# A change to a kernel

A Trainium2 kernel in raw Bass. Each change is traced through the code before it is run; then its result is given, and at the end why.

## The inputs

The reference program's inputs, by name, type and shape:

~~~text
L0_attn_x: float32 [8, 512, 128]
L0_attn_Wq: float32 [128, 1024]
L0_attn_Wk: float32 [128, 1024]
L0_attn_Wv: float32 [128, 1024]
L0_attn_pre_proj: float32 [16, 16]
L0_attn_post_proj: float32 [16, 16]
L0_attn_mem_k: float32 [16, 16, 64]
L0_attn_mem_v: float32 [16, 16, 64]
L0_attn_Wo: float32 [1024, 128]
L0_attn_bo: float32 [128]
L0_ffn_W1: float32 [8, 128, 256]
L0_ffn_b1: float32 [8, 256]
L0_ffn_W3: float32 [8, 128, 256]
L0_ffn_b3: float32 [8, 256]
L0_ffn_W2: float32 [8, 256, 128]
L0_ffn_b2: float32 [8, 128]
L0_ffn_Wg: float32 [128, 8]
L0_ffn_bg: float32 [8]
L0_ffn_Wf: float32 [128, 128]
L0_ffn_bf: float32 [128]
L1_attn_norm_w: float32 [128]
L1_attn_norm_b: float32 [128]
L1_attn_qkv_w: float32 [384, 128]
L1_attn_qkv_b: float32 [384]
L1_attn_proj_w: float32 [128, 128]
L1_attn_proj_b: float32 [128]
L1_ffn_Wr: float32 [128, 8]
L1_ffn_W1: float32 [8, 128, 512]
L1_ffn_b1: float32 [8, 512]
L1_ffn_W2: float32 [8, 512, 128]
L1_ffn_b2: float32 [8, 128]
~~~

## The kernel

This version passes the check below. Parts that the changes do not touch are left out, as marked.

~~~python
import itertools
from contextlib import ExitStack
import numpy as np
import concourse.bass as bass
from concourse import mybir
F32 = mybir.dt.float32
F32R = mybir.dt.float32r
U32 = mybir.dt.uint32
BF16 = mybir.dt.bfloat16
ALU = mybir.AluOpType
ACT = mybir.ActivationFunctionType
AX = mybir.AxisListType
P = 128
B, T, C = 8, 512, 128
NT = T // P
H, DH, NM = 16, 64, 16
HC = H * DH // P
NIT = H // 2
E0, HID0 = 8, 256
E1, HID1 = 8, 512
HM1 = HID1 // P
CAP = int(T / E1 * 1.25)
ROWS_E = B * CAP
NS = ROWS_E // P
HALF = ROWS_E // 2
SLOTS = E1 * ROWS_E
THROWN = 8192.0
PICKS = 2 * NT
EPS = 1e-5
MASKED = -3.3895313892515355e38
KEYS = NM + T
UNITS = 2 * NT
BLOCKS = B * NT
# ... lines 34 to 38 left out
KEEP_AT = (0, 144, 416, 816, 1344)
TURN_AT = (0, 128, 384, 768, 1280)
PARTS = ((0, 0), (0, 1), (1, 0))
assert C == P and NS * P == ROWS_E and E1 == B and TILES0 % NT == 0
class Signal:
    def __init__(self, sem, per_row, preset=0):
        self.sem, self.per_row, self.preset = sem, per_row, preset
    def at(self, b, n):
        return b * self.per_row + (n + self.preset)
def build(nc, x, Wq, Wk, Wv, pre, post, mem_k, mem_v, Wo, bo, W1, b1, W3, b3, W2, b2, Wg, bg, Wf, bf,
          norm_w, norm_b, qkv_w, qkv_b, proj_w, proj_b, Wr, V1, c1, V2, c2, out, x0_slots, y0_slots, x_slots, y_slots):
    with ExitStack() as ctx:
        def sb(name, shape, dt=F32):
            return ctx.enter_context(nc.sbuf_tensor(name, shape, dt))
        def ps(name, shape):
            return ctx.enter_context(nc.psum_tensor(name, shape, F32))
        def sem(name):
            return ctx.enter_context(nc.semaphore(name))
# ... lines 57 to 79 left out
        before = sb("before", [P, P], BF16)
# ... lines 81 to 102 left out
        def v1_hl(e, w):
            return w13_hl[:, (e + 4) % E1, w, :]
# ... lines 105 to 157 left out
        def flat(a):
            return a[:, :, :].rearrange("p a n -> p (a n)")
# ... lines 160 to 243 left out
        def sig(name, per_row, preset=0):
            return Signal(sem(name), per_row, preset)
        def sig0(name, preset=0):
            return Signal(sem(name), 0, preset)
# ... lines 248 to 357 left out
        def bank(i):
            return sc[:, i, :]
        mbs = [mb[:, :], bank(4)]
        def score_slot(u):
            t = u % NT
            n = NM + P * (t + 1)
            if n > 512:
                return sc[:, 0:2, :].rearrange("p a n -> p (a n)")[:, 512 - NM - 256:512 - NM - 256 + n], n
            return bank(2 + t)[:, 0:n], n
        def keep_slot(a, u):
            return a[:, KEEP_AT[u % NT]:KEEP_AT[u % NT + 1]]
        def turn_slot(a, u):
            return a[:, TURN_AT[u % NT]:TURN_AT[u % NT + 1]]
        def entry(name, it):
            if name == "keys0":
                return 4 * it + 1 if it == 0 else 4 * it
            if name == "values1":
                return 4 * it + 5 if it < NIT - 1 else 4 * it + 4
            return 4 * it + {"keys1": 2, "values0": 3}[name]
        def misc_done(b, it, name):
            return misc_ready.sem, misc_ready.at(b, entry(name, it))
        def misc_left(b, it, name):
            return misc_free.sem, misc_free.at(b, entry(name, it))
        SCATTER_AT = ((6, 2), (6, 3), (6, 5), (6, 6), (6, 7), (7, 0), (7, 2), (7, 3))
        G_COPIED, R_COPIED, SU_COPIES, SU_BIASES = 2, 3, 9, 10
        N_M, N_N, N_S, N_V, N_B = 4, 14, 15, 2, 4
        @block.sync
        def _(sp):
            def row(a):
                return a.rearrange("(a n) -> a n", a=1)
            def column(a):
                return a.rearrange("(p a) -> p a", a=1)
            def heads_by_half(a, half):
                return a.rearrange("(c two) k -> two c k", two=2)[half:half + 1].to_broadcast([DH, HC, H])
# ... lines 392 to 441 left out
            def store_y0(q):
                sp.wait_ge(y0_ready, q + 1)
                sp.dma_start(y0_slots[q * T:(q + 1) * T].rearrange("(s p) c -> p s c", p=P),
                             y0_sb[q % 2].rearrange("p (s c) -> p s c", c=C)).then_inc(y0_stored[q % 2], 16)
# ... lines 446 to 454 left out
            def keep_xn1(b):
                sp.wait_ge(xn1_ready.sem, xn1_ready.at(b - 1, 1))
                sp.dma_start(xn_all[:, bass.ds(b - 1, 1), :].rearrange("p o n -> p (o n)"), flat(xn1)
                             ).then_inc(xn1_kept.sem, 16)
            def next_xn(b):
                sp.wait_ge(xnT_ps.sem, xnT_ps.at(b, 1))
                sp.dma_start(flat(xn), xn_all[:, bass.ds(b + 1, 1), :].rearrange("p o n -> p (o n)")
                             ).then_inc(xn_loaded.sem, 16)
# ... lines 463 to 475 left out
            def store_y(e):
                sp.wait_ge(y_ready.sem, e + 1)
                sp.dma_start(y_slots[e * ROWS_E:(e + 1) * ROWS_E].rearrange("(s p) c -> p s c", p=P), y_sb[e % 2]
                             ).then_inc(y_stored[e % 2], 16)
# ... lines 480 to 497 left out
        def _(pool):
# ... lines 499 to 551 left out
            def y0_bias(q):
                pool.wait_ge(y0_copied, q + 1)
                for j in range(NT):
                    e = pool.value_load(tile_e[0:1, NT * q + j:NT * q + j + 1], min_val=0, max_val=E0 - 1)
                    y = y0_sb[q % 2][:, j * C:(j + 1) * C]
                    ins = pool.tensor_tensor(y, y, b2f_b[:, bass.ds(e, 1), :].rearrange("p o c -> p (o c)"), ALU.add)
                ins.then_inc(y0_ready, 1)
# ... lines 559 to 570 left out
            def split(dst, src):
                n = next(casts)
                pool.tensor_copy(dst[0], src).then_inc(cast_done, 1)
                pool.wait_ge(cast_done, n)
                return pool.tensor_tensor(dst[1], src, dst[0], ALU.subtract)
            def split_m(it, k):
                split([mt_hl[:, it, k, w, :] for w in range(2)], mt_all[:, it, k, :]).then_inc(mt_split, 1)
            def split_v1(e):
                split([v1_hl(e, w) for w in range(2)], v1[e]).then_inc(v1_split.sem, 1)
            def next_g(it, k):
                pool.tensor_copy(k_hl[:, :, k, 0:NM], g_hl[:, it % NIT, k, :, :]).then_inc(g_ready[k].sem, 1)
# ... lines 582 to 595 left out
                def each(a):
                    return a.unsqueeze(1).to_broadcast([P, 2, NT, E1])
                def as_picks(i):
                    return picked[:, i, :, :].rearrange("p (k t) e -> p k t e", k=2)
# ... lines 600 to 633 left out
            def scatter(n):
                pool.indirect_dma_start(
                    out=x_slots, out_offset=bass.IndirectOffsetOnAxis(ap=put_at[:, n:n + 1], axis=0),
                    in_=xn1[:, n % NT, :], in_offset=None, bounds_check=SLOTS - 1, oob_is_err=False
                    ).then_inc(scattered.sem, 16)
            def root(b):
                pool.wait_ge(var_ready.sem, var_ready.at(b - 1, 1))
                pool.tensor_tensor(rstd[:, 0:NT], veps[:, 0:NT], neghalf[:, 0:NT], ALU.pow).then_inc(rstd_ready.sem, 1)
            def normalise(b, n, u):
# ... lines 643 to 653 left out
                pool.tensor_scalar(attn_mem[:, t, 2 * (it % NIT) + head // NT, :], src[:, 0:NM],
                                   rden[:, t:t + 1], 1.0, ALU.mult, ALU.mult).then_inc(mem_kept.sem, 1)
            def row(b, tail, last=False):
                def norm(it, u):
                    v = it * UNITS + u
                    normalise(b, v + 1, v)
                def gather0(n):
                    pool.indirect_dma_start(
                        out=y0_pick[:, n // NT, n % NT, :], out_offset=None, in_=y0_slots,
                        in_offset=bass.IndirectOffsetOnAxis(ap=put0[:, n:n + 1], axis=0)).then_inc(y0_taken.sem, 16)
                routing = picks(b) if tail else None
                for it in range(NIT):
                    for u in range(UNITS):
                        if it or u or tail:
                            norm(it, u - 1)
                        if not tail and it + 1 < NIT and u in (2, 5):
                            split_m(it + 1, int(u == 5))
                        if last and 1 <= it <= 4 and u == 5:
                            if it == 1:
                                pool.wait_ge(v_in, 16 * (2 * E1 + 1))
                            split_v1(it - 1)
                        if u == 0:
                            pool.wait_ge(sc_ready.sem, sc_ready.at(b, it * UNITS))
                            pool.nop(nofuse=True)
                            next_g(it, 1)
                        if u == 4:
                            pool.wait_ge(sc_ready.sem, sc_ready.at(b, it * UNITS + 4))
                            pool.nop(nofuse=True)
                            next_g(it + 1, 0)
                        if it == 0 and u == 7:
                            if tail:
                                pool.wait_ge(z0_ready.sem, z0_ready.at(b - 1, 1))
                            pool.nop(nofuse=True)
                            pool.tensor_copy(put0[:, :], take0[:, bass.ds(b, 1), :].rearrange("p o n -> p (o n)"))
                            pool.drain()
                        if 1 <= it <= 4 and u in (3, 6):
                            gather0(2 * (it - 1) + (u == 6))
                        if tail and it == 1 and u == 2:
                            root(b)
                        if tail and (it, u) in ((5, 5), (5, 6), (5, 7), (6, 0), (6, 1)):
                            next(routing)
                        if tail and (it, u) in SCATTER_AT:
                            scatter(SCATTER_AT.index((it, u)))
            row(0, False)
# ... lines 698 to 724 left out
        def _(act):
            def copied(dst, src, stage, scale=1.0):
                act.wait_ge(su_pe, stage)
                act.activation(dst, src, ACT.Copy, scale=scale).then_inc(su_act, 1)
            def folds(first, dst):
                with act.Fori(0, 2) as i:
                    for j in range(2):
                        act.wait_ge(chunk_read.sem, (2 * HC) * i + ((first + j + 2) * HC))
                        act.activation(dst[:, bass.ds(4 * i + 2 * j, 2), :, :].rearrange("p a k c -> p (a k c)"),
                                       bank(j), ACT.Copy).then_inc(fold_copied.sem, 1)
# ... lines 735 to 752 left out
            copied(g_all[:, :, :, :].rearrange("p a k m -> p (a k m)"), bank(3)[:, 0:H * NM], G_COPIED)
            folds(4, n_all)
            copied(r_all[:, :, :].rearrange("p a c -> p (a c)"), bank(2)[:, 0:2 * C], R_COPIED)
            act.wait_ge(routed0, 1)
            for q, src in enumerate((mb[:, :], bank(4), bank(0), bank(1))):
                copied(w2f[:, 2 * q:2 * q + 2, :, :].rearrange("p e m c -> p (e m c)"), src, 4 + q, scale=0.5)
            for q, src in enumerate((bank(3), sa[:, :])):
                copied(b2f_b[:, 4 * q:4 * q + 4, :].rearrange("p e c -> p (e c)"), src, 8 + q)
            def high0(q):
                act.wait_ge(xg0_turned, q + 1)
                if q >= 2:
                    act.wait_ge(up0_ps, 2 * (q - 1))
                act.activation(x0T_hl[q % 2][0], tr[:, :], ACT.Copy).then_inc(x0T_high, 1)
            def tanh0(d):
                act.wait_ge(hu0_ready, d + 1)
                if d >= 2:
                    act.wait_ge(hh0T_ps, d - 1)
                act.activation(hh0[d % 2], hu0[d % 2], ACT.Tanh, scale=0.5).then_inc(th0_ready, 1)
            def turned0(d):
                act.wait_ge(hh0T_ps, d + 1)
                if d >= 2:
                    act.wait_ge(y0_ps, d - 1)
                act.activation(hh0T[d % 2], sa[:, :], ACT.Copy).then_inc(hh0T_ready, 1)
            def y0_out(q):
                act.wait_ge(y0_ps, 2 * q + 2)
                if q >= 2:
                    act.wait_ge(y0_stored[q % 2], 16 * (q // 2))
                act.activation(y0_sb[q % 2], mbs[q % 2], ACT.Copy).then_inc(y0_copied, 1)
            high0(0)
            for d in range(DUOS0 + 3):
                if d % 2 == 0 and d // 2 + 1 < GROUPS0:
                    high0(d // 2 + 1)
                if 1 <= d <= DUOS0:
                    tanh0(d - 1)
                if 2 <= d < DUOS0 + 2:
                    turned0(d - 2)
                if d >= 4 and d % 2 == 0:
                    y0_out(d // 2 - 2)
            def evacuate(b, it, name, dst):
                act.wait_ge(*misc_done(b, it, name))
                return act.activation(dst, mb[:, :], ACT.Copy)
            def x_turned(b):
                act.wait_ge(xnT_ps.sem, xnT_ps.at(b, 1))
                act.activation(xnT[:, :], mb[:, :], ACT.Copy).then_inc(xnT_ready.sem, 1)
            def x_highs(b):
                act.wait_ge(xnT_ready.sem, xnT_ready.at(b, 1))
                act.wait_ge(sc_ready.sem, sc_ready.at(b, 0))
                act.activation(x_hl[:, 0, :], xnT[:, :], ACT.Copy).then_inc(x_high.sem, 1)
            def keys(b, it, k):
                evacuate(b, it, f"keys{k}", k_hl[:, 0, k, NM:KEYS]).then_inc(key_high.sem, 1)
            def exps(b, n, u):
                t = u % NT
                src, w = score_slot(u)
                act.wait_ge(nmax_ready.sem, nmax_ready.at(b, n))
                act.activation(keep_slot(ex, u), src, ACT.Exp, bias=nmax[:, t:t + 1]).then_inc(exp_done.sem, 1)
            def turned(b, n, u):
                t = u % NT
                act.wait_ge(tr_ready.sem, tr_ready.at(b, n))
                act.wait_ge(av_done.sem, av_done.at(b, n - 4))
                act.activation(turn_slot(attnT, u), tr[:, 0:P * (t + 1)], ACT.Copy).then_inc(attnT_ready.sem, 1)
            def mem_turned(b, g):
                act.wait_ge(memT_ps.sem, memT_ps.at(b, g + 1))
                act.activation(memT[:, :], mb[:, :], ACT.Copy).then_inc(memT_ready.sem, 1)
            def row_tail(b):
                act.wait_ge(z0_ready.sem, z0_ready.at(b - 1, 1))
                act.activation(sg[:, :, :], facc[:, :, :], ACT.Tanh, scale=0.5).then_inc(gate_tanh.sem, 1)
                yield
                mem_turned(b - 1, 1)
                yield
                act.wait_ge(xn1T_ps.sem, xn1T_ps.at(b - 1, 1))
                act.activation(xn1T[:, :], mb[:, :], ACT.Copy).then_inc(xn1T_ready.sem, 1)
                yield
                act.wait_ge(logit_ready.sem, logit_ready.at(b - 1, 1))
                act.activation(pr1[:, :, :], lg1[:, :, :], ACT.Exp).then_inc(gexp_done.sem, 1)
                yield
                act.wait_ge(pos_ps.sem, pos_ps.at(b - 1, 1))
                act.activation(pos[:, :, :].rearrange("p t e -> p (t e)"), mb[:, 0:NT * E1], ACT.Copy
                               ).then_inc(pos_ready.sem, 1)
                yield
            ACT_TAIL = {(0, 1): 1, (0, 2): 1, (2, 2): 1, (3, 6): 1, (5, 2): 1}
            def row(b, tail, last=False):
                rest = row_tail(b) if tail else None
                if tail:
                    turned(b, -2, -3)
                keys(b, 0, 0)
                if tail:
                    turned(b, -1, -2)
                for it in range(NIT):
                    for u in range(UNITS):
                        v = it * UNITS + u
                        if it == NIT - 1 and u == 7 and not last:
                            x_highs(b + 1)
                        exps(b, v + 1, v)
                        if it == 0 and u < 3:
                            if u == 0 and tail:
                                turned(b, 0, -1)
                        else:
                            turned(b, v - 2, v - 3)
                        if u == 0:
                            keys(b, it, 1)
                        if u == 1 or u == 6:
                            k = int(u == 6)
                            act.wait_ge(av_done.sem, av_done.at(b, it * UNITS + (k - 1) * NT))
                            evacuate(b, it, f"values{k}", wv[:, :, k, :]).then_inc(misc_free.sem, 1)
                            if it == NIT - 1 and u == 6 and not last:
                                x_turned(b + 1)
                        if u == 4 and it + 1 < NIT:
                            keys(b, it + 1, 0)
                        if it == 4 and u == 3:
                            mem_turned(b, 0)
                        if tail:
                            for _ in range(ACT_TAIL.get((it, u), 0)):
                                next(rest)
            x_turned(0)
            x_highs(0)
            row(0, False)
            with act.Fori(1, B - 1) as b:
                row(b, True)
            row(B - 1, True, last=True)
            for u in (-3, -2, -1):
                turned(B, u + 1, u)
            for _ in row_tail(B):
                pass
            def high(e):
                act.wait_ge(xg_turned.sem, e + 1)
                if e >= 2:
                    act.wait_ge(up_ps.sem, HM1 * (e - 1))
                act.activation(xT_hl[e % 2][0][:, 0:T], tr[:, :], ACT.Copy)
                act.activation(xT_hl[e % 2][0][:, T:ROWS_E], sa[:, 0:P], ACT.Copy).then_inc(xT_ready.sem, 1)
            def relu(e, m):
                act.wait_ge(up_ps.sem, HM1 * e + m + 1)
                if e >= 2:
                    act.wait_ge(down_ps.sem, e - 1)
                act.activation(hid[e % 2][m].rearrange("p (h n) -> p h n", h=2), sc[:, 2 * (m % 2):2 * (m % 2) + 2, 0:HALF],
                               ACT.Relu, bias=c1c[:, e, m:m + 1]).then_inc(up_act.sem, 1)
            high(0)
            for e in range(E1):
                relu(e, 0)
                if e + 1 < E1:
                    high(e + 1)
                relu(e, 2)
            def hnorm(r):
                act.wait_ge(hn_ready.sem, r + 1)
                act.wait_ge(hT_ps.sem, r + 1)
                act.activation(hnT[r % 2], bank(0), ACT.Copy).then_inc(hT_ready.sem, 1)
            hnorm(0)
            for r in range(B + 1):
                if r < B:
                    act.wait_ge(v_ps.sem, r + 1)
                    act.activation(vT[r % 2], bank(1), ACT.Identity, bias=v_bias[:, 0:1]).then_inc(vT_ready.sem, 1)
                    act.wait_ge(cmax_ready.sem, r + 1)
                    act.activation(cw[:, r % 2, :], tr[:, 0:C], ACT.Exp, bias=cmax[:, r % 2:r % 2 + 1], scale=float(1.0 / np.sqrt(T))
                                   ).then_inc(cexp_done.sem, 1)
                    if r + 1 < B:
                        hnorm(r + 1)
                if r:
                    act.wait_ge(z_ready.sem, r)
                    act.activation(zg, z, ACT.Tanh, scale=0.5).then_inc(z_tanh.sem, 1)
                if r < B:
                    act.wait_ge(cwT_ps.sem, r + 1)
                    act.activation(cwT[:, r % 2, :], sa[:, 0:C], ACT.Copy).then_inc(cwT_ready.sem, 1)
                    act.wait_ge(aT_ps.sem, r + 1)
                    act.activation(aT[r % 2], bank(2), ACT.Copy).then_inc(aT_ready.sem, 1)
        @block.vector
        def _(dve):
            for s in (chunk_read, fold_copied):
                dve.memset(den[:, 0:1], 0.0).then_inc(s.sem, s.preset)
                dve.drain()
            for i in range(2):
                blocks = range(16 * i, 16 * i + 16)
                half = slice(16 * i, 16 * i + 16)
                dve.wait_ge(x_in[i], 16)
                for t in blocks:
                    dve.bn_stats(stats[:, t, :], xn_all[:, t // NT, (t % NT) * C:(t % NT + 1) * C])
                dve.drain()
                for t in blocks:
                    dve.bn_aggr(mv[:, t, :], stats[:, t, :])
                dve.drain()
                dve.tensor_scalar(veps[:, half], mv[:, half, 1], EPS, None, ALU.add).then_inc(var0_ready, 1)
            for t in range(BLOCKS):
                if t % 16 == 0:
                    dve.wait_ge(rstd0_ready, t // 16 + 1)
                xb = xn_all[:, t // NT, (t % NT) * C:(t % NT + 1) * C]
                ins = dve.tensor_scalar(xb, xb, mv[:, t, 0:1], rstd[:, t:t + 1], ALU.subtract, ALU.mult)
                if t % NT == NT - 1:
                    ins.then_inc(xn0_ready, 1)
            def top2(pr, lg, rank, red_, a, b_, ties, n, exps):
                dve.drain()
                dve.tensor_reduce(red_, lg, AX.X, ALU.max)
                dve.drain()
                dve.tensor_tensor(lg, lg, red_.unsqueeze(2).to_broadcast([P, n, E0]), ALU.subtract).then_inc(exps[0], 1)
                dve.wait_ge(exps[1], exps[2])
                dve.tensor_reduce(red_, pr, AX.X, ALU.add)
                dve.drain()
                dve.reciprocal(red_, red_)
                dve.drain()
                dve.tensor_tensor(pr, pr, red_.unsqueeze(2).to_broadcast([P, n, E0]), ALU.mult)
                dve.drain()
                other = pr.unsqueeze(2).to_broadcast([P, n, E0, E0])
                own = pr.unsqueeze(3).to_broadcast([P, n, E0, E0])
                dve.tensor_tensor(a, other, own, ALU.is_gt)
                dve.tensor_tensor(b_, other, own, ALU.is_equal)
                dve.drain()
                dve.tensor_tensor(b_, b_, ties.unsqueeze(1).to_broadcast([P, n, E0, E0]), ALU.mult)
                dve.drain()
                dve.tensor_tensor(a, a, b_, ALU.add)
                dve.drain()
                dve.tensor_reduce(rank, a, AX.X, ALU.add)
                dve.drain()
            dve.wait_ge(loaded_v, 16 * N_V)
            dve.wait_ge(consts, 1)
            for i in range(2):
                half = slice(16 * i, 16 * i + 16)
# ... lines 966 to 971 left out
            def by_block(i, k):
                return ids0[:, i, k * BLOCKS:(k + 1) * BLOCKS]
            def weigh(k):
                if k == 0:
                    dve.tensor_scalar(pk0, rank0, 0.5, None, ALU.is_lt)
                else:
                    dve.tensor_scalar(pk0, rank0, 1.0, None, ALU.is_equal)
                dve.drain()
                dve.tensor_tensor(pm0, pk0, pr0, ALU.mult)
                dve.drain()
                dve.tensor_reduce(by_block(0, k), pm0, AX.X, ALU.add)
                dve.drain()
# ... lines 984 to 1022 left out
            def scale_chunks(first, src, col):
                with dve.Fori(0, 2) as i:
                    for j in range(2):
                        for c in range(HC):
                            dve.wait_ge(chunk_read.sem, (2 * HC) * i + ((first + j) * HC + c + 1))
                            dve.nop(nofuse=True)
                            dve.tensor_tensor(scaled[:, c, :, :], src[:, c, :].unsqueeze(1).to_broadcast([P, 4, C]),
                                              col[:, c, bass.ds(8 * i + 4 * j, 4)].unsqueeze(2).to_broadcast([P, 4, C]),
                                              ALU.mult).then_inc(chunk_ready, 1)
# ... lines 1032 to 1051 left out
            def low0(q):
                dve.wait_ge(x0T_high, q + 1)
                dve.tensor_tensor(x0T_hl[q % 2][1], tr[:, :], x0T_hl[q % 2][0], ALU.subtract).then_inc(x0T_low, 1)
            def hidden0(d):
                dve.wait_ge(up0_ps, d + 1)
                if d >= 2:
                    dve.wait_ge(hu0_ready, d - 1)
                for j in range(2):
                    e = dve.value_load(tile_e[0:1, 2 * d + j:2 * d + j + 1], min_val=0, max_val=E0 - 1)
                    ins = dve.tensor_tensor(hb0[d % 2][:, j, :], bank(2 * (d % 2) + j),
                                            b13_b[:, bass.ds(e, 1), :].rearrange("p o n -> p (o n)"), ALU.add)
                ins.then_inc(hb0_ready, 1)
            def silu0(d):
                dve.wait_ge(th0_ready, d + 1)
                dve.scalar_tensor_tensor(out=hh0[d % 2], in0=hh0[d % 2], scalar=1.0, in1=hu0[d % 2],
                                         op0=ALU.add, op1=ALU.mult).then_inc(hh0_ready, 1)
# ... lines 1068 to 1077 left out
            def x_lows(b):
                dve.wait_ge(x_high.sem, x_high.at(b, 1))
                dve.tensor_tensor(x_hl[:, 1, :], xnT[:, :], x_hl[:, 0, :], ALU.subtract).then_inc(x_low.sem, 1)
            def keys_low(b, it, k):
                dve.wait_ge(key_high.sem, key_high.at(b, 2 * it + k + 1))
                dve.nop(nofuse=True)
                dve.tensor_tensor(k_hl[:, 1, k, NM:KEYS], mb[:, :], k_hl[:, 0, k, NM:KEYS], ALU.subtract
                                  ).then_inc(misc_free.sem, 1)
            def top(b, n, u):
                t = u % NT
                src, w = score_slot(u)
                dve.wait_ge(sc_ready.sem, sc_ready.at(b, n))
                dve.nop(nofuse=True)
                dve.max(top8[:, t, :], src).then_inc(top_done.sem, 1)
                dve.wait_ge(top_done.sem, top_done.at(b, n))
                dve.tensor_scalar(nmax[:, t:t + 1], top8[:, t, 0:1], -1.0, None, ALU.mult
                                  ).then_inc(nmax_ready.sem, 1)
            def keep(b, n, u):
                t = u % NT
                src, w = score_slot(u)
                dve.wait_ge(exp_done.sem, exp_done.at(b, n))
                dve.wait_ge(mem_kept.sem, mem_kept.at(b, n - 4))
                dve.scalar_tensor_tensor(out=keep_slot(kept, u), in0=src, scalar=top8[:, t, 7:8],
                                         in1=keep_slot(ex, u), op0=ALU.is_ge, op1=ALU.mult,
                                         accum_out=den[:, t:t + 1]).then_inc(kept_ready.sem, 1)
                dve.wait_ge(kept_ready.sem, kept_ready.at(b, n))
                dve.reciprocal(rden[:, t:t + 1], den[:, t:t + 1]).then_inc(rden_ready.sem, 1)
            def row_tail(b):
                r = b - 1
                dve.wait_ge(y0_taken.sem, y0_taken.at(r, 16 * PICKS))
                for t in range(NT):
                    dve.scalar_tensor_tensor(out=facc[:, t, :], in0=y0_pick[:, 0, t, :], scalar=p0_pick[:, bass.ds(r, 1), t],
                                             in1=bf_b[:, :], op0=ALU.mult, op1=ALU.add)
                yield
                dve.drain()
                for t in range(NT):
                    ins = dve.scalar_tensor_tensor(out=facc[:, t, :], in0=y0_pick[:, 1, t, :],
                                                   scalar=p0_pick[:, bass.ds(r, 1), NT + t],
                                                   in1=facc[:, t, :], op0=ALU.mult, op1=ALU.add)
                ins.then_inc(z0_ready.sem, 1)
                yield
                dve.wait_ge(gate_tanh.sem, gate_tanh.at(r, 1))
                dve.scalar_tensor_tensor(out=sg[:, :, :], in0=sg[:, :, :], scalar=1.0, in1=facc[:, :, :], op0=ALU.add, op1=ALU.mult)
                yield
                dve.drain()
                dve.wait_ge(s0_ready.sem, s0_ready.at(r, 1))
                dve.scalar_tensor_tensor(out=sg[:, :, :], in0=sg[:, :, :], scalar=0.5,
                                         in1=sa[:, :].rearrange("p (t c) -> p t c", t=NT),
                                         op0=ALU.mult, op1=ALU.mult).then_inc(sa_read.sem, 1)
                yield
                x1 = x1_all[:, bass.ds(r, 1), :].rearrange("p o n -> p (o n)")
                dve.drain()
                dve.tensor_tensor(x1, flat(sg), x1, ALU.add)
                yield
                dve.drain()
                for t in range(NT):
                    dve.bn_stats(stats[:, t, :], x1_all[:, bass.ds(r, 1), t * C:(t + 1) * C].rearrange("p o n -> p (o n)"))
                yield
                dve.drain()
                for t in range(NT):
                    dve.bn_aggr(mv[:, t, :], stats[:, t, :])
                dve.drain()
                dve.tensor_scalar(veps[:, 0:NT], mv[:, 0:NT, 1], EPS, None, ALU.add).then_inc(var_ready.sem, 1)
                yield
                dve.wait_ge(rstd_ready.sem, rstd_ready.at(r, 1))
                for t in range(NT):
                    ins = dve.tensor_scalar(xn1[:, t, :], x1_all[:, bass.ds(r, 1), t * C:(t + 1) * C].rearrange("p o n -> p (o n)"),
                                            mv[:, t, 0:1], rstd[:, t:t + 1], ALU.subtract, ALU.mult)
                ins.then_inc(xn1_ready.sem, 1)
                yield
                dve.wait_ge(logit_ps.sem, logit_ps.at(r, 1))
                dve.tensor_copy(lg1[:, :, :], mb[:, 0:NT * E1].rearrange("p (t e) -> p t e", t=NT)
                                ).then_inc(lg1_read.sem, 1)
                dve.drain()
                dve.tensor_reduce(red[:, 0:NT], lg1[:, :, :], AX.X, ALU.max)
                dve.drain()
                dve.tensor_tensor(lg1[:, :, :], lg1[:, :, :], red[:, 0:NT].unsqueeze(2).to_broadcast([P, NT, E1]),
                                  ALU.subtract).then_inc(logit_ready.sem, 1)
                yield
                dve.wait_ge(gexp_done.sem, gexp_done.at(r, 1))
                dve.tensor_reduce(red[:, 0:NT], pr1[:, :, :], AX.X, ALU.add)
                dve.drain()
                dve.reciprocal(red[:, 0:NT], red[:, 0:NT])
                yield
                dve.drain()
                dve.tensor_tensor(pr1[:, :, :], pr1[:, :, :], red[:, 0:NT].unsqueeze(2).to_broadcast([P, NT, E1]), ALU.mult)
                yield
                dve.drain()
                other = pr1[:, :, :].unsqueeze(2).to_broadcast([P, NT, E1, E1])
                own = pr1[:, :, :].unsqueeze(3).to_broadcast([P, NT, E1, E1])
                dve.tensor_tensor(cmpa[:, :, :, :], other, own, ALU.is_gt)
                dve.tensor_tensor(cmpb[:, :, :, :], other, own, ALU.is_equal)
                yield
                dve.drain()
                dve.tensor_tensor(cmpb[:, :, :, :], cmpb[:, :, :, :],
                                  ties1[:, :, :].unsqueeze(1).to_broadcast([P, NT, E1, E1]), ALU.mult)
                yield
                dve.drain()
                dve.tensor_tensor(cmpa[:, :, :, :], cmpa[:, :, :, :], cmpb[:, :, :, :], ALU.add)
                yield
                dve.drain()
                dve.tensor_reduce(rank1[:, :, :], cmpa[:, :, :, :], AX.X, ALU.add)
                dve.drain()
                dve.tensor_scalar(chosen[:, :, :], rank1[:, :, :], 1.5, None, ALU.is_lt).then_inc(chosen_ready.sem, 1)
                yield
                dve.wait_ge(scattered.sem, scattered.at(r, 16 * PICKS))
                dve.wait_ge(xn1_kept.sem, xn1_kept.at(r, 16))
                yield
            DVE_TAIL = {(0, 0): 1, (0, 1): 1, (0, 2): 1, (0, 3): 1, (0, 5): 1, (0, 7): 1, (1, 0): 1, (1, 3): 1,
                        (3, 3): 1, (3, 7): 1, (4, 0): 1, (4, 1): 1, (4, 2): 1, (4, 4): 1, (4, 6): 1, (7, 7): 1}
            def row(b, tail, last=False):
                rest = row_tail(b) if tail else None
                if tail:
                    keep(b, 0, -1)
                keys_low(b, 0, 0)
                for it in range(NIT):
                    for u in range(UNITS):
                        v = it * UNITS + u
                        top(b, v + 1, v)
                        if it == NIT - 1 and u == 7 and not last:
                            x_lows(b + 1)
                        if v:
                            keep(b, v, v - 1)
                        if u == 1:
                            keys_low(b, it, 1)
                        if u == 5 and it + 1 < NIT:
                            keys_low(b, it + 1, 0)
                        if tail:
                            for _ in range(DVE_TAIL.get((it, u), 0)):
                                next(rest)
            dve.wait_ge(x1_in, 16)
            x_lows(0)
            row(0, False)
            with dve.Fori(1, B - 1) as b:
                row(b, True)
            row(B - 1, True, last=True)
            keep(B, 0, -1)
            for _ in row_tail(B):
                pass
            def stats1(r):
                for t in range(NT):
                    dve.bn_stats(stats[:, (r % 2) * NT + t, :], xn_all[:, r, t * C:(t + 1) * C])
                dve.drain()
                for t in range(NT):
                    dve.bn_aggr(mv1[:, r, t, :], stats[:, (r % 2) * NT + t, :])
                dve.drain()
                dve.tensor_scalar(veps1[:, r, :], mv1[:, r, :, 1], EPS, None, ALU.add).then_inc(var1_ready.sem, 1)
            def low(e):
                dve.wait_ge(xT_ready.sem, e + 1)
                dve.tensor_tensor(xT_hl[e % 2][1][:, 0:T], tr[:, :], xT_hl[e % 2][0][:, 0:T], ALU.subtract)
                dve.tensor_tensor(xT_hl[e % 2][1][:, T:ROWS_E], sa[:, 0:P], xT_hl[e % 2][0][:, T:ROWS_E], ALU.subtract
                                  ).then_inc(xT_low.sem, 1)
            def relu(e, m):
                dve.wait_ge(up_ps.sem, HM1 * e + m + 1)
                if e >= 2:
                    dve.wait_ge(down_ps.sem, e - 1)
                dve.tensor_scalar(hid[e % 2][m].rearrange("p (h n) -> p h n", h=2), sc[:, 2 * (m % 2):2 * (m % 2) + 2, 0:HALF],
                                  c1c[:, e, m:m + 1], 0.0, ALU.add, ALU.max).then_inc(up_dve.sem, 1)
            def y_of(e):
                dve.wait_ge(down_ps.sem, e + 1)
                if e >= 2:
                    dve.wait_ge(y_stored[e % 2], 16 * (e // 2))
                c2_e = c2_b[:, e, :].unsqueeze(1)
                dve.tensor_tensor(y_sb[e % 2][:, 0:NT, :], mbs[0].rearrange("p (s c) -> p s c", c=C),
                                  c2_e.to_broadcast([P, NT, C]), ALU.add)
                dve.tensor_tensor(y_sb[e % 2][:, NT:NS, :], mbs[1][:, 0:C].rearrange("p (s c) -> p s c", c=C),
                                  c2_e.to_broadcast([P, NS - NT, C]), ALU.add).then_inc(y_ready.sem, 1)
            dve.wait_ge(xn1_kept.sem, xn1_kept.at(B, 0))
            dve.wait_ge(v_in, 16 * (2 * E1 + 1))
            stats1(0)
            low(0)
            for e in range(E1):
                relu(e, 1)
                if e:
                    y_of(e - 1)
                if e + 1 < E1:
                    low(e + 1)
                    stats1(e + 1)
                relu(e, 3)
            def hnorm(r):
                dve.wait_ge(rstd1_ready.sem, r + 1)
                if r >= 2:
                    dve.wait_ge(hT_ps.sem, r - 1)
                for t in range(NT):
                    ins = dve.tensor_scalar(hn[r % 2][:, t, :], xn_all[:, r, t * C:(t + 1) * C], mv1[:, r, t, 0:1],
                                            rstd1[:, r, t:t + 1], ALU.subtract, ALU.mult)
                ins.then_inc(hn_ready.sem, 1)
            hnorm(0)
            y_of(E1 - 1)
            for r in range(B + 1):
                last = r - 1
                if r < B:
                    dve.wait_ge(qk_ps.sem, r + 1)
                    for j in range(2):
                        ins = dve.tensor_tensor(
                            qk[r % 2][:, 2 * j:2 * j + 2, :, :].rearrange("p t a c -> p t (a c)"),
                            mbs[j].rearrange("p (t n) -> p t n", t=2),
                            qk_bias[:, :, :].rearrange("p a c -> p (a c)").unsqueeze(1).to_broadcast([P, 2, 2 * C]), ALU.add)
                    ins.then_inc(qk_ready.sem, 1)
                if r:
                    dve.wait_ge(proj_ps.sem, r)
                    dve.tensor_tensor(s1[last % 2], bank(3), s1[last % 2], ALU.add).then_inc(s1_ready.sem, 1)
                if r < B:
                    dve.wait_ge(cw_ps.sem, r + 1)
                    dve.tensor_reduce(cmax[:, r % 2:r % 2 + 1], tr[:, 0:C], AX.X, ALU.max)
                    dve.drain()
                    dve.tensor_scalar(cmax[:, r % 2:r % 2 + 1], cmax[:, r % 2:r % 2 + 1], float(-1.0 / np.sqrt(T)), None, ALU.mult
                                      ).then_inc(cmax_ready.sem, 1)
                    dve.tensor_tensor(s1[r % 2].rearrange("p (t c) -> p t c", t=NT), xn_all[:, r, :].rearrange("p (t c) -> p t c", t=NT),
                                      pb_b[:, :].unsqueeze(1).to_broadcast([P, NT, C]), ALU.add)
# ... lines 1288 to 1317 left out
        def _(pe):
            def folds(first, lhsT):
                with pe.Fori(0, 2) as i:
                    for j in range(2):
                        pe.wait_ge(fold_copied.sem, 2 * i + (first + j + 1))
                        for c in range(HC):
                            pe.wait_ge(chunk_ready, (2 * HC) * i + ((first + j) * HC + c + 1))
                            ins = pe.matmul(bank(j), lhsT[:, c, :], scaled[:, c, :, :].rearrange("p k n -> p (k n)"),
                                            start=(c == 0), stop=(c == HC - 1))
                            ins.then_inc(chunk_read.sem, 1)
            def turn(dst, src):
                for t in range(NT):
                    ins = pe.transpose(dst[:, t * P:(t + 1) * P], src[:, t * C:(t + 1) * C], ident[:, :])
                return ins
# ... lines 1332 to 1396 left out
            def turned0(q):
                pe.wait_ge(xg0_loaded[q % 2], 16 * (q // 2 + 1))
                if q:
                    pe.wait_ge(x0T_low, q)
                turn(tr, xg0[q % 2].rearrange("p s c -> p (s c)")).then_inc(xg0_turned, 1)
# ... lines 1402 to 1416 left out
            def hh_turned0(d):
                pe.wait_ge(hh0_ready, d + 1)
                if d:
                    pe.wait_ge(hh0T_ready, d)
                turn(sa, hh0[d % 2]).then_inc(hh0T_ps, 1)
# ... lines 1422 to 1462 left out
            def turned(b, n, u):
                t = u % NT
                pe.wait_ge(attn_ready.sem, attn_ready.at(b, n))
                pe.wait_ge(attnT_ready.sem, attnT_ready.at(b, n - 1))
                src = turn_slot(attn, u)
                for j in range(t + 1):
                    ins = pe.transpose(tr[:, j * P:(j + 1) * P], src[:, j * P:(j + 1) * P], ident[:, :])
                ins.then_inc(tr_ready.sem, 1)
            def attend(b, n, u):
                t = u % NT
                k = u % UNITS // NT
                pe.wait_ge(attnT_ready.sem, attnT_ready.at(b, n))
                src = turn_slot(attnT, u)
                for j in range(t + 1):
                    ins = pe.matmul(sa[:, t * C:(t + 1) * C], src[:, j * P:(j + 1) * P], wv[:, j, k, :],
                                    start=False, stop=False, skip_group_check=True)
                ins.then_inc(av_done.sem, 1)
            def misc(b, it, name, guard, pieces):
                pe.wait_ge(*guard)
                for at, width, lhsT, rhs, start, stop in pieces:
                    ins = pe.matmul(mb[:, at:at + width], lhsT, rhs, start=start, stop=stop)
                ins.then_inc(misc_ready.sem, 1)
                return misc_left(b, it, name)
            def keys(b, it, k, guard, first):
                if first:
                    pe.wait_ge(mt_split, 2 * it + k + 1)
                return misc(b, it, f"keys{k}", guard, [(0, T, mt_hl[:, it, k, w, :], x_hl[:, m, :], i == 0, i == 2)
                                                       for i, (w, m) in enumerate(PARTS)])
            def values(b, it, k, guard):
                return misc(b, it, f"values{k}", guard, [(t * C, C, xnT[:, t * P:(t + 1) * P], n_all[:, it, k, :], True, True)
                                                         for t in range(NT)])
            def x_turned(b, guard):
                if guard is not None:
                    pe.wait_ge(*guard)
                pe.wait_ge(xn_loaded.sem, xn_loaded.at(b, 16))
                pe.nop(nofuse=True)
                turn(mb, flat(xn)).then_inc(xnT_ps.sem, 1)
            def mem_turned(b, g, guard):
                pe.wait_ge(*guard)
                pe.wait_ge(mem_kept.sem, mem_kept.at(b, NIT * UNITS * (g + 1) // 2))
                for t in range(NT):
                    ins = pe.transpose(mb[:, t * P:(t + 1) * P],
                                       attn_mem[:, t, 8 * g:8 * g + 8, :].rearrange("p h m -> p (h m)"), ident[:, :])
                ins.then_inc(memT_ps.sem, 1)
                return memT_ready.sem, memT_ready.at(b, g + 1)
            def mem_attend(b, g):
                pe.wait_ge(memT_ready.sem, memT_ready.at(b, g + 1))
                for t in range(NT):
                    ins = pe.matmul(sa[:, t * C:(t + 1) * C], memT[:, t * P:(t + 1) * P], r_all[:, g, :],
                                    start=False, stop=(g == 1), skip_group_check=True)
                return ins
            def xn1_turned(b, guard):
                pe.wait_ge(*guard)
                pe.wait_ge(xn1_ready.sem, xn1_ready.at(b - 1, 1))
                pe.nop(nofuse=True)
                turn(mb, flat(xn1)).then_inc(xn1T_ps.sem, 1)
                return xn1T_ready.sem, xn1T_ready.at(b - 1, 1)
            def logits(b, guard):
                pe.wait_ge(*guard)
                pe.wait_ge(xn1T_ready.sem, xn1T_ready.at(b - 1, 1))
                for t in range(NT):
                    ins = pe.matmul(mb[:, t * E1:(t + 1) * E1], xn1T[:, t * P:(t + 1) * P], wr[:, :], start=True, stop=True)
                ins.then_inc(logit_ps.sem, 1)
                return lg1_read.sem, lg1_read.at(b - 1, 1)
            def positions(b, guard):
                pe.wait_ge(*guard)
                pe.wait_ge(chosen_ready.sem, chosen_ready.at(b - 1, 1))
                for t in range(NT):
                    for s in range(t + 1):
                        ins = pe.matmul(mb[:, t * E1:(t + 1) * E1], before[:, :] if s == t else ones_h[:, :],
                                        chosen[:, s, :], start=(s == 0), stop=(s == t))
                ins.then_inc(pos_ps.sem, 1)
                return pos_ready.sem, pos_ready.at(b - 1, 1)
            def row(b, tail, last=False):
                guard = (xnT_ready.sem, xnT_ready.at(b, 1))
                if tail:
                    turned(b, -2, -3)
                    attend(b, -3, -4)
                pe.wait_ge(x_low.sem, x_low.at(b, 1))
                guard = keys(b, 0, 0, guard, not tail)
                if tail:
                    turned(b, -1, -2)
                    attend(b, -2, -3)
                for it in range(NIT):
                    for u in range(UNITS):
                        v = it * UNITS + u
                        if u == 6:
                            guard = values(b, it, 1, guard)
                        if it == NIT - 1 and u == 7 and not last:
                            x_turned(b + 1, guard)
                        if tail and (it, u) == (2, 2):
                            guard = xn1_turned(b, guard)
                        if tail and (it, u) == (3, 2):
                            guard = logits(b, guard)
                        if tail and (it, u) == (5, 2):
                            guard = positions(b, guard)
                        if u == 3:
                            if it == 0 and tail:
                                mem_attend(b - 1, 1).then_inc(s0_ready.sem, 1)
                            if it == 4:
                                guard = mem_turned(b, 0, guard)
                        scores(b, v + 1, v)
                        if it == 0 and u < 3:
                            if tail:
                                if u == 0:
                                    turned(b, 0, -1)
                                    attend(b, -1, -2)
                                if u == 1:
                                    attend(b, 0, -1)
                                if u == 2:
                                    guard = mem_turned(b - 1, 1, guard)
                        else:
                            turned(b, v - 2, v - 3)
                            if v >= 4:
                                attend(b, v - 3, v - 4)
                        if it == 0 and u == 3:
                            if tail:
                                pe.wait_ge(sa_read.sem, sa_read.at(b - 1, 1))
                                pe.nop(nofuse=True)
                            pe.matmul(sa[:, :], ones_row[:, :], bo_row[:, :, :].to_broadcast([1, NT, C]),
                                      start=True, stop=False, skip_group_check=True)
                        if u == 0:
                            guard = keys(b, it, 1, guard, not tail)
                        if u == 1:
                            guard = values(b, it, 0, guard)
                        if u == 4 and it + 1 < NIT:
                            guard = keys(b, it + 1, 0, guard, not tail)
                        if it == 4 and u == 7:
                            mem_attend(b, 0)
            pe.wait_ge(y0_copied, GROUPS0)
            pe.wait_ge(hh0T_ready, DUOS0)
            x_turned(0, None)
            row(0, False)
            with pe.Fori(1, B - 1) as b:
                row(b, True)
            row(B - 1, True, last=True)
            for u in (-3, -2, -1):
                turned(B, u + 1, u)
                attend(B, u, u - 1)
            attend(B, 0, -1)
            guard = mem_turned(B - 1, 1, misc_left(B - 1, NIT - 1, "values1"))
            mem_attend(B - 1, 1).then_inc(s0_ready.sem, 1)
            guard = positions(B, logits(B, xn1_turned(B, guard)))
            def turned_in(e):
                pe.wait_ge(xg_loaded[e % 2], 16 * (e // 2 + 1))
                if e:
                    pe.wait_ge(xT_low.sem, e)
                for s in range(NS):
                    dst = tr[:, s * P:(s + 1) * P] if s < NT else sa[:, 0:P]
                    ins = pe.transpose(dst, xg[e % 2][:, s, :], ident[:, :])
                ins.then_inc(xg_turned.sem, 1)
            def up(e, m):
                if m == 0:
                    pe.wait_ge(xT_low.sem, e + 1)
                    pe.wait_ge(v1_split.sem, e + 1)
                if e or m >= 2:
                    n = 2 * e + m // 2
                    pe.wait_ge(*((up_dve.sem, n) if m % 2 else (up_act.sem, n)))
                for half in range(2):
                    for i, (w, x_) in enumerate(PARTS):
                        ins = pe.matmul(bank(2 * (m % 2) + half)[:, 0:HALF], v1_hl(e, w)[:, m * P:(m + 1) * P],
                                        xT_hl[e % 2][x_][:, half * HALF:(half + 1) * HALF], start=(i == 0), stop=(i == 2))
                ins.then_inc(up_ps.sem, 1)
            def down(e, which):
                for s in which:
                    if s == 0:
                        pe.wait_ge(up_act.sem, 2 * e + 2)
                        pe.wait_ge(up_dve.sem, 2 * e + 2)
                        if e == 0:
                            pe.wait_ge(v_in, 16 * (2 * E1 + 1))
                        if e:
                            pe.wait_ge(y_ready.sem, e)
                    dst = mbs[0][:, s * C:(s + 1) * C] if s < NT else mbs[1][:, 0:C]
                    for m in range(HM1):
                        ins = pe.matmul(dst, hid[e % 2][m][:, s * P:(s + 1) * P], v2[:, e, m, :],
                                        start=(m == 0), stop=(m == HM1 - 1))
                    if s == NS - 1:
                        ins.then_inc(down_ps.sem, 1)
            pe.wait_ge(*guard)
            turned_in(0)
            for e in range(E1):
                up(e, 0)
                up(e, 1)
                if e + 1 < E1:
                    turned_in(e + 1)
                if e:
                    down(e - 1, (0, 1))
                up(e, 2)
                if e:
                    down(e - 1, (2, 3))
                up(e, 3)
                if e:
                    down(e - 1, (4,))
            down(E1 - 1, range(NS))
            def hn_turned(r):
                pe.wait_ge(hn_ready.sem, r + 1)
                if r:
                    pe.wait_ge(hT_ready.sem, r)
                turn(bank(0), flat(hn[r % 2])).then_inc(hT_ps.sem, 1)
            pe.wait_ge(up_act.sem, 2 * E1)
            pe.wait_ge(up_dve.sem, 2 * E1)
            hn_turned(0)
            for r in range(B + 1):
                if r < B:
                    pe.wait_ge(hT_ready.sem, r + 1)
                    pe.wait_ge(*((qk_ready.sem, r) if r else (y_ready.sem, E1)))
                    for t in range(NT):
                        ins = pe.matmul(mbs[t // 2][:, (t % 2) * 2 * C:(t % 2 + 1) * 2 * C], hnT[r % 2][:, t * P:(t + 1) * P],
                                        qkvT[:, 0:2, :].rearrange("p a c -> p (a c)"), start=True, stop=True)
                    ins.then_inc(qk_ps.sem, 1)
                    if r:
                        pe.wait_ge(vT_ready.sem, r)
                    pe.matmul(bank(1), qkvT[:, 2, :], hnT[r % 2], start=True, stop=True).then_inc(v_ps.sem, 1)
                if r:
                    pe.wait_ge(aT_ready.sem, r)
                    if r >= 2:
                        pe.wait_ge(s1_ready.sem, r - 1)
                    for t in range(NT):
                        ins = pe.matmul(bank(3)[:, t * C:(t + 1) * C], aT[(r - 1) % 2][:, t * P:(t + 1) * P], projT[:, :],
                                        start=True, stop=True)
                    ins.then_inc(proj_ps.sem, 1)
                if r < B:
                    pe.wait_ge(qk_ready.sem, r + 1)
                    if r:
# ... lines 1687 to 1701 left out
_INS = ["L0_attn_x", "L0_attn_Wq", "L0_attn_Wk", "L0_attn_Wv", "L0_attn_pre_proj", "L0_attn_post_proj",
# ... lines 1703 to 1706 left out
_BY_CHUNK = ("L1_ffn_b1",)
_ROWS_OF_HEADS = ("L0_attn_Wq", "L0_attn_Wk", "L0_attn_Wv")
_MEMORY = ("L0_attn_mem_k", "L0_attn_mem_v")
_TURNED = ("L0_attn_post_proj", "L0_ffn_b2", "L1_attn_qkv_w", "L1_attn_proj_w")
def kernel(**inputs):
# ... lines 1712 to 1715 left out
    for name in _INS:
# ... lines 1717 to 1729 left out
        args.append(nc.dram_tensor(name, a.shape, mybir.dt.from_np(a.dtype), kind="ExternalInput").ap())
    args.append(nc.dram_tensor("out", (B, T, C), F32, kind="ExternalOutput").ap())
    for name, n in (("x0_slots", SLOTS0), ("y0_slots", SLOTS0), ("x_slots", SLOTS), ("y_slots", SLOTS)):
        args.append(nc.dram_tensor(name, (n, C), F32, kind="Internal").ap())
# ... lines 1734 to 1737 left out
~~~

## The check

Each version is built for the chip and then run in the instruction-level simulator with its race detector on. The run must end, and the outputs must be finite and agree with the reference within bounds. A version can fail by a data race, a semaphore race, a deadlock, NaN or inf, wrong values, a read of memory that it has not written, or a refusal by the build. The simulator fills memory that was never written with NaN and refuses most reads of bytes that still belong to an earlier tile.

## Change 1, to the kernel above

~~~diff
--- before.py
+++ after.py
@@ -850,7 +850,10 @@
                             turned(b, v - 2, v - 3)
                         if u == 0:
                             keys(b, it, 1)
-                        if u == 1 or u == 6:
+                        if tail:
+                            for _ in range(ACT_TAIL.get((it, u), 0)):
+                                next(rest)
+                        if u == 2 or u == 6:
                             k = int(u == 6)
                             act.wait_ge(av_done.sem, av_done.at(b, it * UNITS + (k - 1) * NT))
                             evacuate(b, it, f"values{k}", wv[:, :, k, :]).then_inc(misc_free.sem, 1)
@@ -860,9 +863,6 @@
                             keys(b, it + 1, 0)
                         if it == 4 and u == 3:
                             mem_turned(b, 0)
-                        if tail:
-                            for _ in range(ACT_TAIL.get((it, u), 0)):
-                                next(rest)
             x_turned(0)
             x_highs(0)
             row(0, False)
@@ -1184,7 +1184,7 @@
                 dve.wait_ge(xn1_kept.sem, xn1_kept.at(r, 16))
                 yield
             DVE_TAIL = {(0, 0): 1, (0, 1): 1, (0, 2): 1, (0, 3): 1, (0, 5): 1, (0, 7): 1, (1, 0): 1, (1, 3): 1,
-                        (3, 3): 1, (3, 7): 1, (4, 0): 1, (4, 1): 1, (4, 2): 1, (4, 4): 1, (4, 6): 1, (7, 7): 1}
+                        (3, 2): 1, (3, 7): 1, (4, 0): 1, (4, 1): 1, (4, 2): 1, (4, 4): 1, (4, 6): 1, (7, 7): 1}
             def row(b, tail, last=False):
                 rest = row_tail(b) if tail else None
                 if tail:
@@ -1583,7 +1583,7 @@
                                       start=True, stop=False, skip_group_check=True)
                         if u == 0:
                             guard = keys(b, it, 1, guard, not tail)
-                        if u == 1:
+                        if u == 2:
                             guard = values(b, it, 0, guard)
                         if u == 4 and it + 1 < NIT:
                             guard = keys(b, it + 1, 0, guard, not tail)
~~~

### Trace

1. Hunks, in order.
   - ACT `row`, first hunk: the `ACT_TAIL` steps move ahead of the values evacuation. The values0 evacuation goes from u=1 to u=2; it reads `mb`, writes `wv[:, :, 0, :]` and increments `misc_free`.
   - ACT `row`, second hunk: the old `ACT_TAIL` place at the end of the step is removed.
   - DVE: key `(3, 3)` of `DVE_TAIL` becomes `(3, 2)`, which moves the `lg1` read of `mb`.
   - PE: `values(b, it, 0, guard)` goes from u=1 to u=2. It stays at the end of the step, so at u=2 it now follows the tail uses of `mb`.

2. Does the count in `entry` still match the order on `mb`? For it=0 it gives keys0=1, keys1=2, values0=3, then keys0(1)=4, values1(0)=5. For it=3 it gives keys1=14, values0=15, keys0(4)=16, values1=17. At it=7: 30, 31, then values1=32. PE issues at u=0, 2, 4, 6, so the order is kept. ACT takes keys1 at u=0, values0 at u=2, keys0 at u=4. DVE's `keys_low` stays at u=1 and u=5. The tail uses of `mb` do not touch `misc_ready` or `misc_free`. The numbers agree.

3. Is `wv` half 0 filled before it is read? Unit 8·it is attended at v=8·it+4, n=8·it+1, after `pe.wait_ge(attnT_ready.sem, attnT_ready.at(b, n))`. ACT makes that count in `turned(b, v - 2, v - 3)` at u=3, one step after the evacuation at u=2. The ScalarE queue is strict FIFO per the Trainium skill. Values1 at u=6 before the turn at u=7 has the same spacing. For it=0 the first turn of unit 0 is also u=3. Ordered.

4. Is half 0 overwritten while still in use? The wait is `av_done.at(b, it * UNITS - 4)`. For it=1 it asks n=4, which is unit 3, attended at v=7, before PE reaches v=10. For it=7 it asks n=52, unit 51, attended at v=55. `(k - 1) * NT` still covers the last reader of half 0.

5. it=0, u=2 with tail: PE does scores, then `mem_turned(b - 1, 1, guard)`, then values0. The guard is now keys1's `misc_left`, count 2, given by DVE `keys_low` at u=1. That waits `key_high`, so both ACT's and DVE's reads of `mb` are finished. Values0 then waits `memT_ready`. ACT does exps, the tail step `mem_turned(b - 1, 1)`, then the evacuation, in the same order as PE. Had the tail stayed after the evacuation, ACT would wait for values0 and PE for `memT_ready`; the first hunk's move closes that.

6. it=2, u=2: `xn1_turned` waits keys1's release, made by DVE in step (2,1). That step needs scores 17, exps 16 and ACT's keys1 from u=0, all issued earlier; the old values0 waited on this release at the end of u=1, the same point. PE goes on to scores 18, turn and attend, then values0 waits `xn1T_ready`. ACT's exps 18 and `turned(b, 16, 15)` need only what PE issues before values0, then `xn1T` is copied, then values0 is evacuated. No cycle.

7. it=3, u=2: `logits` hands on `lg1_read`, and values0 waits for it at the end of u=2. Could DVE be stuck first? With (3,3) it would first run `top` of unit 27, whose scores PE issues after values0: a cycle. With (3,2) DVE needs only scores 26, issued between logits and values0. It also runs `keep(b, 26, 25)`, whose exps is ACT's u=1 work. Then it reads `mb` and increments `lg1_read`. The cycle is cut.

8. Does the new key disturb DVE's generator? The entries still number 16 in order: `lg1` is ninth, after xn1 at (1,3) and before (3,7). `logit_ready` comes before ACT's (3,6) Exp, whose `gexp_done` serves (3,7). The previous row's `lg1` Exp was waited through `gexp_done`.

9. it=5, u=2: `positions` needs `chosen_ready` from (4,6), and values0 waits `pos_ready`. ACT copies `pos` at (5,2) before evacuating. Pool's first routing step is at (5,5); the body of `picks` is left out, but `pos_ready` precedes the PE's u=3 work.

10. it=4, u=3: `mem_turned(b, 0, guard)` takes values0's release from ACT's u=2, and ACT's own `mem_turned` is at u=3. Keys0(5) at u=4 waits `memT_ready`. Good. At (0,1) ACT's tanh needs only `z0_ready` of DVE's (0,1), whose keep needs exps of u=0; no loop back. Non-tail row 0: values0 simply waits keys1's release.

11. The waits inside `scores` and `normalise` are partly unseen, but their places are unchanged. Each use of `mb` is handed on by a guard, and ACT, DVE and PE order their uses alike. The riskiest access is values0 at (3,2) overwriting `mb` after the logits; `lg1_read` closes it, with DVE's step at (3,2) keeping it free of a cycle. The forecast is a pass.

Verdict before the run: it passes the check (chance of passing: 90 in 100).

### Result

The version passed the check. It also gave the right result on a Trainium2 chip.

## Why change 1 passed

A near version deadlocked:

~~~text
DeadlockException: Deadlock detected!
simulate(): machine quiescent with 37 timeline(s) still parked — deadlock:
  core 0 I-16168: parked on SemWait { wait: SyncWait { sync_type: semaphore, id: 191, ant_name: Some("lg1_read"), wait_mode: sem_ge_reg, wait_value: None, wait_reg: Some("PE_PE___fori_15575_i_snap_15578") }, receive_overhead_ns: 29 }
  core 0 I-18863: parked on SemWait { wait: SyncWait { sync_type: semaphore, id: 172, ant_name: Some("xnT_ps"), wait_mode: sem_ge_reg, wait_value: None, wait_reg: Some("SP_tmp_215") }, receive_overhead_ns: 0 }
[cut]
~~~

From that version to this one:

~~~diff
--- before.py
+++ after.py
@@ -1185,5 +1185,5 @@
                 yield
             DVE_TAIL = {(0, 0): 1, (0, 1): 1, (0, 2): 1, (0, 3): 1, (0, 5): 1, (0, 7): 1, (1, 0): 1, (1, 3): 1,
-                        (3, 3): 1, (3, 7): 1, (4, 0): 1, (4, 1): 1, (4, 2): 1, (4, 4): 1, (4, 6): 1, (7, 7): 1}
+                        (3, 2): 1, (3, 7): 1, (4, 0): 1, (4, 1): 1, (4, 2): 1, (4, 4): 1, (4, 6): 1, (7, 7): 1}
             def row(b, tail, last=False):
                 rest = row_tail(b) if tail else None
~~~

The place nearest to breaking is `mb` at (3, 2). PE now runs `logits`, then scores of unit 26, then `values(b, it, 0, guard)`, whose guard is `lg1_read`. Only DVE's ninth tail step, the copy of `mb` to `lg1`, gives that signal.

Keyed at (3, 3), that step sits behind `top(b, v + 1, v)` with v=27. Scores of unit 27 come after values0 in PE's program, and values0 waits for `lg1_read`: a cycle. Keyed `(3, 2): 1`, the step needs only scores of unit 26, which PE issues before values0.

The near version differs in this key alone. Its message shows a wait on `lg1_read` with a wait register named `PE_PE___fori_15575_i_snap_15578`, likely the guard of values0 inside the `Fori`. SP's wait on `xnT_ps` is likely downstream.

In the kernel before the change values0 came at u=1, so `lg1_read` was first awaited by keys0 at u=4, after scores 27; (3, 3) was safe there.

The moved `ACT_TAIL` steps match PE's new order at (0, 2), (2, 2) and (5, 2): each tail copy of `mb` precedes values0's evacuation. Leaving them after it was not run.

The deciding rule comes from the code: a step that releases a guard must not wait for work its waiter issues later.

The trace in hindsight. Step 7 decided it: it put scores 26 between logits and values0, scores 27 after values0, and predicted the cycle that the near version's `lg1_read` wait bears out. Recounting agrees: v=26 and 27 at it=3, sixteen `DVE_TAIL` entries against sixteen yields with `lg1` ninth, `misc_ready` 14 to 17 for it=3, and `av_done` 4 and 52. The pass settles for the simulator the doubts over the left-out `scores`, `normalise` and `picks`; step 9 touched `picks` but rested on the printed `pos_ready` guard. Step 5's counter-case, the ACT tail after the evacuation, stays not run.

To carry over. When a use of a shared PSUM bank moves later on one engine, find which guard it now waits for, and check that the step giving that guard needs nothing the waiter issues afterwards. Check too that every engine serving the bank keeps the same order of uses.
